# A change to a kernel

A Trainium2 kernel in raw Bass for eight cores. Each change is traced through the code before it is run; then its result is given, and at the end why.

## The inputs

From the reference program:

~~~python
kernel_name = 'mk_seq_postln_d1_jaxref_2048_a7640d'
def setup_inputs(seed: int = 0):
    np.random.seed(seed)
    _w = jnp.asarray
    def _L0_attn_setup():
        import jax, jax.numpy as jnp
        import numpy as np
        B, S, D, H = (2, 2048, 2048, 16)
        HD = D // H
        key = jax.random.key(seed)
        kx, kq, kk, kv, ko = jax.random.split(key, 5)
        scale = 1.0 / np.sqrt(D)
        return {'x': jax.random.normal(kx, (B, S, D), dtype=jnp.float32), 'wq': jax.random.normal(kq, (D, D), dtype=jnp.float32) * scale, 'wk': jax.random.normal(kk, (D, D), dtype=jnp.float32) * scale, 'wv': jax.random.normal(kv, (D, D), dtype=jnp.float32) * scale, 'wo': jax.random.normal(ko, (D, D), dtype=jnp.float32) * scale}
    _L0_attn_in = _L0_attn_setup()
    def _L0_ffn_setup():
        import jax, jax.numpy as jnp
        import numpy as np
        RANK = 64
        SCALING = 1.0 / RANK
        TEMPERATURE = 1.0
        key = jax.random.key(seed)
        k_x, k_a, k_b, k_w = jax.random.split(key, 4)
        B_, S, D = (4, 2048, 2048)
        E, R, O = (8, RANK, 2048)
        x = jax.random.normal(k_x, (B_, S, D), dtype=jnp.float32)
        A = jax.random.normal(k_a, (E, R, D), dtype=jnp.float32) * (1.0 / np.sqrt(D))
        Bw = jax.random.normal(k_b, (E, O, R), dtype=jnp.float32) * 0.02
        Wr = jax.random.normal(k_w, (E, D), dtype=jnp.float32) * (1.0 / np.sqrt(D))
        br = jnp.zeros((E,), dtype=jnp.float32)
        return {'x': x, 'A': A, 'B': Bw, 'Wr': Wr, 'br': br}
    _L0_ffn_in = _L0_ffn_setup()
    _d = {
        "L0_attn_x": _L0_attn_in["x"],
        "L0_attn_wq": _L0_attn_in["wq"],
        "L0_attn_wk": _L0_attn_in["wk"],
        "L0_attn_wv": _L0_attn_in["wv"],
        "L0_attn_wo": _L0_attn_in["wo"],
        "L0_ffn_A": _L0_ffn_in["A"],
        "L0_ffn_B": _L0_ffn_in["B"],
        "L0_ffn_Wr": _L0_ffn_in["Wr"],
        "L0_ffn_br": _L0_ffn_in["br"],
    }
    _x0 = _d["L0_attn_x"]
    _d["L0_attn_x"] = jax.random.normal(jax.random.fold_in(jax.random.key(seed), 1), (4, 4096, 2048), dtype=_x0.dtype)
    del _x0
    return _d
~~~

## The kernel

This version passes the check below. Lines that stand in the diff are not repeated here, as marked.

~~~python
import numpy as np
import ml_dtypes
import concourse.bass as bass
import concourse.mybir as mybir
from concourse.bass_utils import run_bass_kernel_spmd
F32 = mybir.dt.float32
BF16 = mybir.dt.bfloat16
AF = mybir.ActivationFunctionType
ALU = mybir.AluOpType
AX = mybir.AxisListType
D = 2048
S = 4096
NQ = 2048
H = 16
HD = 128
NE = 8
RK = 64
EPS = 1e-5
def dap(t, off, dims):
    return bass.AP(t, off, [list(d) for d in dims])
def build_nc():
    nc = bass.Bass("TRN2", target_bir_lowering=False)
    xch = nc.dram_tensor("xch", [8, 128, 8192], F32, kind="ExternalInput")
    xres = nc.dram_tensor("xres", [4, 128, 8192], F32, kind="ExternalInput")
    wh = nc.dram_tensor("wh", [H, 128, 6144], F32, kind="ExternalInput")
    woch = nc.dram_tensor("woch", [4, 128, 8192], F32, kind="ExternalInput")
    ATd = nc.dram_tensor("ATd", [128, 16 * NE * RK], F32, kind="ExternalInput")
    BTd = nc.dram_tensor("BTd", [128, 4 * D], F32, kind="ExternalInput")
    WrTd = nc.dram_tensor("WrTd", [128, 16 * NE], F32, kind="ExternalInput")
    brb = nc.dram_tensor("brb", [128, NE], F32, kind="ExternalInput")
    identd = nc.dram_tensor("identd", [128, 128], BF16, kind="ExternalInput")
    y = nc.dram_tensor("y", [NQ, D], F32, kind="ExternalOutput")
    xbf = nc.dram_tensor("xbf", [8, 4, 128, 2048], BF16)
    adram = nc.dram_tensor("adram", [H, 128, NQ], BF16)
    from contextlib import ExitStack
    ctx = ExitStack()
    e = ctx.enter_context
    big1 = e(nc.sbuf_tensor("big1", [128, 32768], BF16))
    big2 = e(nc.sbuf_tensor("big2", [128, 32768], BF16))
# ... lines 40 to 51 stand in the diff
    obuf = [big3[:, 24576 + i * 4096:24576 + (i + 1) * 4096].bitcast(F32) for i in range(2)]
    ost = [e(nc.sbuf_tensor(f"ost{i}", [128, 512], BF16)) for i in range(2)]
    negm = e(nc.sbuf_tensor("negm", [128, 12], F32))
    negM = e(nc.sbuf_tensor("negM", [128, 4], F32))
    lsum = e(nc.sbuf_tensor("lsum", [128, 12], F32))
# ... lines 57 to 64 stand in the diff
    lgts = e(nc.sbuf_tensor("lgts", [128, 16], F32))
    wrtb = e(nc.sbuf_tensor("wrtb", [128, 128], BF16))
    brs = e(nc.sbuf_tensor("brs", [128, NE], F32))
# ... lines 68 to 74 stand in the diff
    psT = e(nc.psum_tensor("psT", [128, 2048], BF16))
    psE = e(nc.psum_tensor("psE", [128, 1024], F32))
    def sem(name):
        return e(nc.semaphore("s_" + name))
    sLd, sLdG = sem("ld"), sem("ldg")
    sW0, sW = sem("w0"), [sem("wa"), sem("wb")]
    sX, sXS = [sem("x0"), sem("x1")], [sem("xs0"), sem("xs1")]
# ... lines 82 to 110 stand in the diff
    for i in range(8):
        c_item[("xr" if i % 2 else "wo", i // 2)] = (i % 3, 16 * (i // 3 + 1))
    def x1T_block(mc, qt):
        base = (mc % 4) * 2048 + qt * 128
        return B_[mc // 4][:, base:base + 128]
    def vch_router(qt):
        return 14 + 4 * qt + (7 if qt >= 8 else 0)
    def sch_router(qt):
        return 3 + qt + (1 if qt >= 8 else 0)
    with nc.Block() as block:
# ... lines 121 to 134 stand in the diff
            eng.dma_start(wrtb[:, :], WrTd.ap()[:, :]).then_inc(sLdG, 16)
            for p in range(2):
                eng.wait_ge(sXS[p], 64)
            for hp in range(1, H):
# ... lines 139 to 152 stand in the diff
                eng.dma_start(B_[i][:, 0:heads * 2048],
                              dap(adram, 4 * i * 128 * NQ, [[NQ, 128], [128 * NQ, heads], [1, NQ]])
                              ).then_inc(sB[i], 16)
            for i in range(8):
                slot, g = i % 3, i // 2
                if i == 0:
                    eng.wait_ge(sAV, NG - 4)
                elif i < 3:
                    eng.wait_ge(sAV, NG)
                elif (i - 3) % 2 == 0:
                    eng.wait_ge(sOP, 16 * ((i - 3) // 2 + 1))
                else:
                    eng.wait_ge(sR1, 16 * ((i - 3) // 2 + 1))
                eng.dma_start(C_[slot][:, :], (xres if i % 2 else woch).ap()[g, :, :]).then_inc(sC[slot], 16)
            eng.wait_ge(sOP, 64)
            eng.dma_start(C_[0][:, :], ATd.ap()[:, :]).then_inc(sWF, 16)
            eng.wait_ge(sR1, 64)
            eng.dma_start(C_[1][:, :], BTd.ap()[:, :]).then_inc(sBC, 16)
        @block.sync
        def _(eng):
            for i, (dst, src) in enumerate(((identb, identd), (brs, brb))):
# ... lines 174 to 217 stand in the diff
                    eng.wait_ge(sOUT, 16 * qt)
                eng.dma_start(y.ap()[qt * 128:(qt + 1) * 128, :], obuf[qt % 2]).then_inc(sOUT, 16)
# ... lines 220 to 250 stand in the diff
                    mm = eng.matmul(psS[:, (s % 2) * 1024 + j * 512:(s % 2) * 1024 + (j + 1) * 512],
                                    QB[h % 2][:, r * 128:(r + 1) * 128],
# ... lines 253 to 285 stand in the diff
                eng.wait_ge(sB[i], 16)
            for gq in range(64):
                g, qt, half = gq // 16, gq % 16, gq % 2
                if qt == 0:
                    eng.wait_ge(sC[c_item[("wo", g)][0]], c_item[("wo", g)][1])
                if gq > 1:
                    eng.wait_ge(sR1, gq - 1)
                for dc in range(16):
                    mm = eng.matmul(psD[:, half * 512:(half + 1) * 512],
                                    B_[dc // 4][:, (dc % 4) * 2048 + qt * 128:(dc % 4) * 2048 + (qt + 1) * 128],
# ... lines 296 to 304 stand in the diff
                    eng.wait_ge(sLdG, 16)
                    eng.wait_ge(sLd, 32)
                if qt > 1:
# ... lines 308 to 327 stand in the diff
                        eng.wait_ge(sX2, yi - 1)
                    for pair in range(4):
                        mm = eng.matmul(psE[:, (yi % 2) * 512:(yi % 2 + 1) * 512],
                                        C_[2][:, pair * 2048 + qt * 128:pair * 2048 + (qt + 1) * 128],
                                        C_[1][:, pair * 2048 + oc * 512:pair * 2048 + (oc + 1) * 512],
                                        start=(pair == 0), stop=(pair == 3))
                    mm.then_inc(sYY, 1)
# ... lines 335 to 354 stand in the diff
                b = (R % 3) * 4
                eng.wait_ge(sN, R + 1)
                eng.activation(fch[:, b:b + 4], negm[:, b:b + 4], AF.Exp, scale=np.float32(-1.0),
# ... lines 358 to 386 stand in the diff
                eng.activation(X[:, :], src, AF.Square, accum_out=stcol[:, col:col + 1]).then_inc(sSQ, 1)
            def deviation(lo, b, s2, vch):
                eng.wait_ge(sVCH, vch)
                eng.activation(stcol[:, b + lo:b + lo + 8], stcol[:, s2 + lo:s2 + lo + 8], AF.Sqrt,
                               bias=np.float32(EPS)).then_inc(sSCH, 1)
            for qt in range(16):
                eng.wait_ge(sR1, 48 + qt + 1)
# ... lines 394 to 411 stand in the diff
                    deviation(0, 16, 48, vch_router(7) + 4 + 4)
            deviation(8, 16, 48, vch_router(15) + 4 + 4)
        @block.vector
        def _(eng):
            def maximum(s):
                R, c = s // 4, s % 4
                b = (R % 3) * 4
                eng.wait_ge(sS, s + 1)
                eng.reduce_max(negm[:, b + c:b + c + 1], psS[:, (s % 2) * 1024:(s % 2 + 1) * 1024],
                               axis=AX.X, negate=True).then_inc(sM, 1)
                if c == 3:
                    eng.wait_ge(sM, s + 1)
                    eng.tensor_reduce(negM[:, R % 3:R % 3 + 1], negm[:, b:b + 4], axis=AX.X,
                                      op=ALU.min).then_inc(sN, 1)
            def gains(R):
                b = (R % 3) * 4
                eng.wait_ge(sF, R + 1)
                eng.wait_ge(sE, 4 * R + 4)
                eng.tensor_mul(den[:, 0:4], fch[:, b:b + 4], lsum[:, b:b + 4]).then_inc(sDV, 1)
                eng.wait_ge(sDV, 3 * R + 1)
                eng.reduce_sum(den[:, 4:5], den[:, 0:4], axis=AX.X).then_inc(sDV, 1)
                eng.wait_ge(sDV, 3 * R + 2)
                eng.reciprocal(den[:, 5:6], den[:, 4:5]).then_inc(sDV, 1)
                eng.wait_ge(sDV, 3 * R + 3)
                eng.tensor_scalar(gch[:, b:b + 4], fch[:, b:b + 4], den[:, 5:6], None, ALU.mult).then_inc(sG, 1)
            def rescale(R, c):
# ... lines 438 to 446 stand in the diff
                    if c == 0:
                        gains(R)
                    elif c < 3:
                        rescale(R, 2 * c - 2)
                        rescale(R, 2 * c - 1)
# ... lines 452 to 457 stand in the diff
                eng.tensor_scalar(cols(a), cols(s1), float(1.0 / D), None, ALU.mult).then_inc(sVCH, 1)
                eng.tensor_scalar(cols(b), cols(s2), float(1.0 / D), None, ALU.mult).then_inc(sVCH, 1)
                eng.wait_ge(sVCH, vch + 2)
                eng.tensor_mul(cols(s1), cols(a), cols(a)).then_inc(sVCH, 1)
                eng.wait_ge(sVCH, vch + 3)
                eng.tensor_sub(cols(s2), cols(b), cols(s1)).then_inc(sVCH, 1)
                eng.wait_ge(sSCH, sch + 1)
                eng.reciprocal(cols(s1), cols(b)).then_inc(sVCH, 1)
                eng.wait_ge(sVCH, vch + 5)
                eng.tensor_mul(cols(b), cols(a), cols(s1)).then_inc(sVCH, 1)
                eng.wait_ge(sVCH, vch + 6)
                eng.tensor_scalar(cols(s2), cols(b), -1.0, None, ALU.mult).then_inc(sVCH, 1)
            for gq in range(64):
                g, qt, half = gq // 16, gq % 16, gq % 2
                sxr, cxr = c_item[("xr", g)]
                eng.wait_ge(sOP, gq + 1)
                if qt == 0:
                    eng.wait_ge(sC[sxr], cxr)
                eng.tensor_add(A_[qt][:, g * 512:(g + 1) * 512], psD[:, half * 512:(half + 1) * 512],
                               C_[sxr][:, qt * 512:(qt + 1) * 512]).then_inc(sR1, 1)
                if g == 3:
                    eng.wait_ge(sR1, 48 + qt + 1)
                    eng.reduce_sum(stcol[:, qt:qt + 1], A_[qt][:, :], axis=AX.X).then_inc(sST, 1)
                    if qt % 8 == 7:
                        eng.wait_ge(sST, qt + 1)
                        eng.wait_ge(sSQ, qt + 1)
                        ln_finalize(0, 16, 32, 48, qt - 7, 7 * (qt // 8), qt // 8)
            def write_y(qt, vch):
                eng.wait_ge(sVCH, vch)
                if qt > 1:
                    eng.wait_ge(sOUT, 16 * (qt - 1))
                eng.tensor_scalar(obuf[qt % 2], A_[qt][:, :], stcol[:, 32 + qt:33 + qt],
                                  stcol[:, 48 + qt:49 + qt], ALU.mult, ALU.add).then_inc(sN2, 1)
            for qt in range(16):
                eng.wait_ge(sVCH, 7 if qt < 8 else 14)
                eng.tensor_scalar(A_[qt][:, :], A_[qt][:, :], stcol[:, qt:qt + 1], stcol[:, 16 + qt:17 + qt],
                                  ALU.mult, ALU.add).then_inc(sN1, 1)
            for qt in range(16):
                hf, v0, s0 = qt % 2, vch_router(qt), sch_router(qt)
                lg8 = lgts[:, hf * 8:hf * 8 + 8]
                eng.wait_ge(sH, qt + 1)
                if qt == 0:
                    eng.wait_ge(sLd, 32)
                if qt >= 2:
                    eng.wait_ge(sSCH, sch_router(qt - 2))
                eng.tensor_add(lg8, psA[:, hf * 512:hf * 512 + 8], brs[:, :]).then_inc(sLG, 1)
                if qt >= 1:
                    eng.wait_ge(sSCH, sch_router(qt - 1))
                eng.wait_ge(sLG, qt + 1)
                eng.reduce_max(smf[:, 16:17], lg8, axis=AX.X, negate=True).then_inc(sVCH, 1)
                eng.reduce_max(smf[:, 17:18], lg8, axis=AX.X).then_inc(sVCH, 1)
                eng.wait_ge(sSCH, s0)
                eng.reciprocal(smf[:, 19:20], smf[:, 18:19]).then_inc(sVCH, 1)
                eng.tensor_scalar(smf[:, 8:16], lg8, smf[:, 17:18], None, ALU.is_ge).then_inc(sVCH, 1)
                eng.wait_ge(sVCH, v0 + 4)
                eng.tensor_scalar(coefT[:, qt * 8:(qt + 1) * 8], smf[:, 8:16], smf[:, 19:20],
# ... lines 514 to 520 stand in the diff
                                           coefT[:, qt * 8 + ex:qt * 8 + ex + 1], None, ALU.mult)
                ts.then_inc(sMK, 1)
                for oc in range(4):
                    yi = qt * 4 + oc
                    eng.wait_ge(sYY, yi + 1)
                    eng.scalar_tensor_tensor(A_[qt][:, oc * 512:(oc + 1) * 512],
                                             psE[:, (yi % 2) * 512:(yi % 2 + 1) * 512], 1.0 / 64.0,
                                             A_[qt][:, oc * 512:(oc + 1) * 512],
                                             ALU.mult, ALU.add).then_inc(sX2, 1)
                eng.wait_ge(sX2, 4 * (qt + 1))
                eng.reduce_sum(stcol[:, 32 + qt:33 + qt], A_[qt][:, :], axis=AX.X).then_inc(sST, 1)
                if qt == 7:
                    eng.wait_ge(sST, 24)
                    eng.wait_ge(sSQ, 24)
                    ln_finalize(32, 48, 0, 16, 0, v0 + 4, s0)
                if qt >= 8:
                    write_y(qt - 8, vch_router(8))
            eng.wait_ge(sST, 32)
            eng.wait_ge(sSQ, 32)
            ln_finalize(32, 48, 0, 16, 8, vch_router(15) + 4, sch_router(15))
            for qt in range(8, 16):
                write_y(qt, vch_router(15) + 4 + 7)
    ctx.close()
    return nc
_NC_CACHE = None
def _get_nc():
    global _NC_CACHE
    if _NC_CACHE is None:
        _NC_CACHE = build_nc()
    return _NC_CACHE
def columns(a, n):
    w = a.shape[1] // n
    return np.ascontiguousarray(a.reshape(16, 128, n, w).transpose(2, 1, 0, 3).reshape(n, 128, 16 * w))
def make_in_maps(L0_attn_x, L0_attn_wq, L0_attn_wk, L0_attn_wv, L0_attn_wo,
                 L0_ffn_A, L0_ffn_B, L0_ffn_Wr, L0_ffn_br):
    x = np.asarray(L0_attn_x, dtype=np.float32)
    per_head = [columns(np.asarray(w, np.float32).T, H) for w in (L0_attn_wk, L0_attn_wq, L0_attn_wv)]
    A = np.asarray(L0_ffn_A, np.float32).transpose(2, 0, 1).reshape(D, NE * RK)
    B = np.asarray(L0_ffn_B, np.float32).transpose(0, 2, 1).reshape(4, 128, D)
    shared = {
        "wh": np.ascontiguousarray(np.concatenate(per_head, axis=2)),
        "woch": columns(np.asarray(L0_attn_wo, np.float32).T, 4),
        "ATd": columns(A, 1)[0],
        "BTd": np.ascontiguousarray(B.transpose(1, 0, 2).reshape(128, 4 * D)),
        "WrTd": columns(np.asarray(L0_ffn_Wr, np.float32).T, 1)[0],
        "brb": np.ascontiguousarray(
            np.broadcast_to(np.asarray(L0_ffn_br, np.float32).reshape(1, NE), (128, NE))),
        "identd": np.eye(128, dtype=ml_dtypes.bfloat16),
    }
    in_maps = []
    for c in range(8):
        b, hf = c // 2, c % 2
        own = x[b, hf * NQ:(hf + 1) * NQ, :]
        oth = x[b, (1 - hf) * NQ:(2 - hf) * NQ, :]
        m = dict(shared)
        m["xch"] = columns(np.concatenate([own.T, oth.T], axis=1), 8)
        m["xres"] = columns(own, 4)
        in_maps.append(m)
    return in_maps
def kernel(**inputs):
    in_maps = make_in_maps(**inputs)
    nc = _get_nc()
    res = run_bass_kernel_spmd(nc, in_maps, core_ids=list(range(8)))
    out = np.empty((4, 4096, 2048), dtype=np.float32)
    for c in range(8):
        b, hf = c // 2, c % 2
        out[b, hf * NQ:(hf + 1) * NQ, :] = res.results[c]["y"]
    return out
~~~

## The check

Each version is built for the chip and then run in the instruction-level simulator with its race detector on. The run must end, and the outputs must be finite and agree with the reference within bounds. A version can fail by a data race, a semaphore race, a deadlock, NaN or inf, wrong values, a read of memory that it has not written, or a refusal by the build. The simulator fills memory that was never written with NaN and refuses most reads of bytes that still belong to an earlier tile. The race detector takes semaphore waits and drains, with what follows from them, as order. Queue order serves between TensorE's matmuls and transposes, except in the row-tile case below; on another engine it does not order a compute instruction's write after an earlier compute instruction's read, whatever the distance. It also counts as data races, when nothing orders them, two engines on one PSUM bank and 32-partition quadrant, reads included; two matmuls from different row tiles of one tiling mode into one bank and quadrant; and two Pool instructions in which different Q7 cores both read or both write the same 16 partitions, the cores being counted from each operand's start partition. A wait on an engine's compute instruction covers its earlier compute instructions. Most reads of SBUF or PSUM bytes last written under another tensor's name are refused, padding included.

## Change 1, to the kernel above

~~~diff
--- before.py
+++ after.py
@@ -40,12 +40,13 @@
     big3 = e(nc.sbuf_tensor("big3", [128, 32768], BF16))
     XB = [big1[:, i * 8192:(i + 1) * 8192] for i in range(2)]
     WB = [big1[:, 16384 + i * 6144:16384 + (i + 1) * 6144] for i in range(2)]
-    VT = big1[:, 28672:32768]
+    VT = [big1[:, 28672 + i * 512:28672 + (i + 1) * 512] for i in range(2)]
     PT = [big2[:, i * 16384:(i + 1) * 16384] for i in range(2)]
     KB = [big3[:, i * 10240:i * 10240 + 4096] for i in range(2)]
     VB = [big3[:, i * 10240 + 4096:i * 10240 + 8192] for i in range(2)]
     QB = [big3[:, i * 10240 + 8192:(i + 1) * 10240] for i in range(2)]
-    PB = [big3[:, 20480 + i * 4096:20480 + (i + 1) * 4096] for i in range(3)]
+    pb3 = e(nc.sbuf_tensor("pb3", [128, 4096], BF16))
+    PB = [big3[:, 20480 + i * 4096:20480 + (i + 1) * 4096] for i in range(3)] + [pb3[:, :]]
     A_ = [big2[:, i * 2048:(i + 1) * 2048] for i in range(16)]
     B_ = [big1[:, i * 8192:(i + 1) * 8192] for i in range(4)]
     C_ = [big3[:, i * 8192:(i + 1) * 8192] for i in range(3)]
@@ -57,8 +58,8 @@
     fch = e(nc.sbuf_tensor("fch", [128, 12], F32))
     gch = e(nc.sbuf_tensor("gch", [128, 12], F32))
     den = e(nc.sbuf_tensor("den", [128, 8], F32))
-    X = e(nc.sbuf_tensor("X", [128, 2048], BF16))
-    mh = e(nc.sbuf_tensor("mh", [128, 1024], BF16))
+    X = pb3[:, 0:2048]
+    mh = pb3[:, 2048:3072]
     coefT = e(nc.sbuf_tensor("coefT", [128, 128], F32))
     stcol = e(nc.sbuf_tensor("stcol", [128, 64], F32))
     smf = e(nc.sbuf_tensor("smf", [128, 32], F32))
@@ -68,7 +69,8 @@
     identb = e(nc.sbuf_tensor("identb", [128, 128], BF16))
     with nc.psum_tensor("psS", [128, 2048], F32) as psS, \
             nc.psum_tensor("psP", [128, 1024], F32) as psP, \
-            nc.psum_tensor("psO", [128, 1024], F32) as psO:
+            nc.psum_tensor("psO", [128, 512], F32) as psO, \
+            nc.psum_tensor("psQ", [128, 1024], BF16) as psQ:
         pass
     psA = e(nc.psum_tensor("psA", [128, 1024], F32))
     psD = e(nc.psum_tensor("psD", [128, 1024], F32))
@@ -82,29 +84,66 @@
     sPJ, sPE = sem("proj"), sem("projev")
     sS, sM, sE = sem("score"), sem("max"), sem("exp")
     sN, sF, sG, sDV, sRS = sem("negmax"), sem("factor"), sem("gain"), sem("den"), sem("scaled")
-    sT = [sem("pt%d" % j) for j in range(4)]
-    sV, sAV, sO = sem("vt"), sem("av"), sem("oev")
+    sTP, sTA, sTD = sem("turned"), sem("turnedA"), sem("turnedD")
+    sAV, sO = sem("av"), sem("oev")
     sOS = [sem("ost0"), sem("ost1")]
     sB = [sem("bl%d" % j) for j in range(4)]
     sC = [sem("c0"), sem("c1"), sem("c2")]
     sOP, sR1, sST, sSQ = sem("op"), sem("r1"), sem("st1"), sem("sq1")
     sVCH, sSCH, sN1 = sem("vch"), sem("sch"), sem("n1")
     sTX, sTXS = sem("tx"), sem("txes")
-    sTD = [sem("td%d" % qt) for qt in range(16)]
     sWF, sBC, sH, sLG, sCO, sMK = sem("wF"), sem("bc"), sem("h"), sem("lg"), sem("co"), sem("mk")
     sYY, sX2, sN2, sOUT = sem("yy"), sem("x2"), sem("n2"), sem("out")
     NSTEP = 64 * H
     NRB = 16 * H
     NG = 4 * H
-    LAG = 7
+    TLAG = 10
+    VLAG = TLAG + 17
+    TINY = float(2.0 ** -126)
+    jobs, job_no, bank_of, prev_user = [], {}, [], []
+    units = [[] for _ in range(H + 1)]
+    def add_job(item, bank):
+        p = len(jobs)
+        prev_user.append(max([q for q in range(max(0, p - 6), p) if bank_of[q] == bank], default=-1))
+        job_no[item] = p
+        jobs.append(item)
+        bank_of.append(bank)
+        return p
+    mm_jobs = 0
+    for hp in range(H):
+        for t in range(8):
+            for kind in (("K", "Q", "V") if t < 4 else ("K", "V")):
+                bank = mm_jobs % 2
+                mm_jobs += 1
+                back = (hp, t - 1) if t else (hp - 1, 7)
+                if kind == "V" and back[0] >= 0:
+                    q = add_job(("T",) + back, 1 - bank)
+                    p = add_job((kind, hp, t), bank)
+                    units[hp] += [(p, k) for k in range(8)] + [(q, 0)] + [(p, k) for k in range(8, 16)]
+                else:
+                    p = add_job((kind, hp, t), bank)
+                    units[hp] += [(p, k) for k in range(16)]
+    units[H] = [(add_job(("T", H - 1, 7), mm_jobs % 2), 0)]
+    def pass_of(p):
+        return jobs[p][1] + (jobs[p][0] == "T" and jobs[p][2] == 7)
+    def turn_units(s):
+        hp = s // 64 + 1
+        n = len(units[hp])
+        if hp == H:
+            return units[hp] if s % 64 == 6 else []
+        return [units[hp][u] for u in range(n) if u * 64 // n == s % 64]
+    def turn_jobs(s):
+        return [p for p, k in turn_units(s) if k == (15 if jobs[p][0] != "T" else 0)]
+    flips = [("x", 0, 0), ("x", 0, 1)]
+    for qt in range(16):
+        flips += [("x", qt + 1, 0), ("x", qt + 1, 1)] if qt < 15 else []
+        flips += [("m", qt, 0)]
+    flip_no = {item: n for n, item in enumerate(flips)}
+    AV_FIRST = [0, 0, 3] + [6 + 2 * i for i in range(14)]
+    def evac_count(i):
+        return (3 * (i // 4) + i % 4, i // 4 + 1)
     def x_scratch(t):
         return dap(xbf, t * 128 * 8192, [[2048, 128], [128 * 2048, 4], [1, 2048]])
-    def job(i):
-        return (i // 3, i % 3) if i < 12 else (4 + (i - 12) // 2, 2 * ((i - 12) % 2))
-    def k_job(t):
-        return 3 * t if t < 4 else 12 + 2 * (t - 4)
-    def v_job(t):
-        return 3 * t + 2 if t < 4 else 13 + 2 * (t - 4)
     def x_count(hp, t):
         return 16 * (4 * hp + t // 2 + 1)
     c_item = {}
@@ -121,14 +160,14 @@
         @block.gpsimd
         def _(eng):
             def weights(hp):
-                eng.wait_ge(sPJ, 20 * (hp - 1))
+                eng.wait_ge(sPJ, job_no[("V", hp - 2, 7)] + 1)
                 eng.dma_start(WB[hp % 2][:, :], wh.ap()[hp, :, :]).then_inc(sW[hp % 2], 16)
             eng.dma_start(WB[0][:, 0:2048], wh.ap()[0, :, 0:2048]).then_inc(sW0, 16)
             eng.dma_start(XB[0][:, :], xch.ap()[0, :, :]).then_inc(sX[0], 16)
             eng.dma_start(WB[0][:, 2048:6144], wh.ap()[0, :, 2048:6144]).then_inc(sW[0], 16)
             eng.dma_start(XB[1][:, :], xch.ap()[1, :, :]).then_inc(sX[1], 16)
             for t in range(2, 8):
-                eng.wait_ge(sPJ, v_job(t - 2) + 1)
+                eng.wait_ge(sPJ, job_no[("V", 0, t - 2)] + 1)
                 eng.wait_ge(sXS[t % 2], 16 * (t // 2))
                 eng.dma_start(XB[t % 2][:, :], xch.ap()[t, :, :]).then_inc(sX[t % 2], 16)
             eng.dma_start(WB[1][:, :], wh.ap()[1, :, :]).then_inc(sW[1], 16)
@@ -139,14 +178,11 @@
                 for t in range(8):
                     if hp + 1 < H and t == 2:
                         weights(hp + 1)
-                    prev = 20 * hp + v_job(t - 2) if t >= 2 else 20 * (hp - 1) + v_job(t + 6)
-                    eng.wait_ge(sPJ, prev + 1)
+                    eng.wait_ge(sPJ, job_no[("V", hp, t - 2) if t >= 2 else ("V", hp - 1, t + 6)] + 1)
                     eng.dma_start(XB[t % 2].rearrange("p (n f) -> p n f", n=4), x_scratch(t)).then_inc(sX[t % 2], 16)
-            eng.wait_ge(sPJ, 20 * H)
+            eng.wait_ge(sPJ, len(jobs))
             for i in range(4):
                 heads = 4 if i < 3 else 3
-                if i == 3:
-                    eng.wait_ge(sV, 128 * H)
                 last = 4 * (4 * i + heads) - 1
                 eng.wait_ge(sOS[0], 16 * ((last - 1) // 2 + 1))
                 eng.wait_ge(sOS[1], 16 * (last // 2 + 1))
@@ -174,44 +210,13 @@
                 if i:
                     eng.wait_ge(sLd, 16 * i)
                 eng.dma_start(dst[:, :], src.ap()[:, :]).then_inc(sLd, 16)
-            def v_piece(hp, t):
-                if t == 0 and hp >= 1:
-                    eng.wait_ge(sV, 128 * hp)
-                if t == 0 and hp >= 2:
-                    eng.wait_ge(sAV, 4 * (hp - 1))
-                eng.wait_ge(sPE, 20 * hp + v_job(t) + 1)
-                eng.dma_start_transpose(
-                    VB[hp % 2][:, t * 512:(t + 1) * 512].rearrange("p (n d) -> p n d", n=4),
-                    VT[:, t * 512:(t + 1) * 512]).then_inc(sV, 16)
             for t in range(8):
                 eng.wait_ge(sX[t % 2], x_count(0, t))
                 eng.dma_start(x_scratch(t), XB[t % 2].rearrange("p (n f) -> p n f", n=4)).then_inc(sXS[t % 2], 16)
-                if t >= 1:
-                    v_piece(0, t - 1)
-            v_piece(0, 7)
-            for R in range(NRB):
-                G, j, h, rr = R // 4, R % 4, R // 16, R % 16
-                eng.wait_ge(sRS, 4 * (R + 1))
-                if G >= 2:
-                    eng.wait_ge(sAV, G - 1)
-                if R >= 4:
-                    eng.wait_ge(sT[j], 16 * G)
-                eng.dma_start_transpose(
-                    PT[G % 2].rearrange("p (k q) -> p k q", k=32)[:, :, j * 128:(j + 1) * 128],
-                    PB[R % 3][:, :]).then_inc(sT[j], 16)
-                if h + 1 < H and rr >= 8:
-                    v_piece(h + 1, rr - 8)
-                Gs = G - 2
-                if j == 2 and 0 <= Gs < NG - 4:
-                    eng.wait_ge(sO, Gs + 1)
-                    eng.dma_start(adram.ap()[Gs // 4, :, (Gs % 4) * 512:(Gs % 4 + 1) * 512],
-                                  ost[Gs % 2][:, :]).then_inc(sOS[Gs % 2], 16)
-            for qt in range(16):
-                eng.wait_ge(sN1, qt + 1)
-                for bq in range(4):
-                    eng.dma_start_transpose(
-                        B_[bq].rearrange("p (m q) -> p m q", m=4)[:, :, qt * 128:(qt + 1) * 128],
-                        A_[qt][:, bq * 512:(bq + 1) * 512]).then_inc(sTD[qt], 16)
+            for G in range(NG - 4):
+                eng.wait_ge(sO, G + 1)
+                eng.dma_start(adram.ap()[G // 4, :, (G % 4) * 512:(G % 4 + 1) * 512],
+                              ost[G % 2][:, :]).then_inc(sOS[G % 2], 16)
             for qt in range(16):
                 eng.wait_ge(sN2, qt + 1)
                 if qt:
@@ -220,31 +225,39 @@
             eng.wait_ge(sOUT, 16 * 16)
         @block.tensor
         def _(eng):
-            def project(hp, n):
-                i, k = n // 16, n % 16
-                t, m = job(i)
-                p = 20 * hp + i
+            def project(p, k):
+                kind, hp, t = jobs[p]
+                bank = psP[:, bank_of[p] * 512:(bank_of[p] + 1) * 512]
                 if k == 0:
-                    if i == 0:
-                        if hp == 0:
-                            eng.wait_ge(sW0, 16)
-                        else:
-                            eng.wait_ge(sW[hp % 2], 16 * (hp // 2 + 1))
-                    if hp == 0 and i == 1:
+                    if p == 0:
+                        eng.wait_ge(sW0, 16)
+                    if p == 1:
                         eng.wait_ge(sW[0], 16)
-                    if m == 0:
+                    if hp >= 1 and (kind, t) == ("K", 0):
+                        eng.wait_ge(sW[hp % 2], 16 * (hp // 2 + 1))
+                    if kind == "K":
                         eng.wait_ge(sX[t % 2], x_count(hp, t))
-                    if p >= 2:
-                        eng.wait_ge(sPE, p - 1)
-                mm = eng.matmul(psP[:, (p % 2) * 512:(p % 2 + 1) * 512],
-                                WB[hp % 2][:, m * 2048 + k * 128:m * 2048 + (k + 1) * 128],
+                    if kind == "T":
+                        if p == job_no[("T", 0, 0)]:
+                            eng.wait_ge(sLd, 16)
+                        eng.wait_ge(sPE, job_no[("V", hp, t)] + 1)
+                    if prev_user[p] >= 0:
+                        eng.wait_ge(sPE, prev_user[p] + 1)
+                if kind == "T":
+                    for j in range(4):
+                        mm = eng.transpose(bank.bitcast(BF16)[:, j * 128:(j + 1) * 128],
+                                           VT[t % 2][:, j * 128:(j + 1) * 128], identb[:, :])
+                    mm.then_inc(sPJ, 1)
+                    return
+                m = "KQV".index(kind)
+                mm = eng.matmul(bank, WB[hp % 2][:, m * 2048 + k * 128:m * 2048 + (k + 1) * 128],
                                 XB[t % 2][:, k * 512:(k + 1) * 512], start=(k == 0), stop=(k == 15))
                 if k == 15:
                     mm.then_inc(sPJ, 1)
             def scores(s):
                 h, r, c = s // 64, (s % 64) // 4, s % 4
                 if s % 64 == 0:
-                    eng.wait_ge(sPE, 20 * h + k_job(7) + 1)
+                    eng.wait_ge(sPE, job_no[("K", h, 7)] + 1)
                 if s >= 2:
                     eng.wait_ge(sE, s - 1)
                 for j in range(2):
@@ -253,33 +266,44 @@
                                     KB[h % 2][:, c * 1024 + j * 512:c * 1024 + (j + 1) * 512],
                                     start=True, stop=True)
                 mm.then_inc(sS, 1)
-            def values(u):
-                G, v = u // 16, u % 16
-                if v == 0:
-                    for j in range(4):
-                        eng.wait_ge(sT[j], 16 * (G + 1))
+            def turned(i):
+                R, c = i // 4, i % 4
+                eng.wait_ge(sRS, i + 1)
+                if i >= 1:
+                    acts, dves = evac_count(i - 1)
+                    eng.wait_ge(sTA, acts)
+                    eng.wait_ge(sTD, dves)
+                for w in range(8):
+                    mm = eng.transpose(psQ[:, w * 128:(w + 1) * 128],
+                                       PB[R % 4][:, c * 1024 + w * 128:c * 1024 + (w + 1) * 128], identb[:, :])
+                mm.then_inc(sTP, 1)
+            def values(G, first, last):
+                if first == 0:
+                    eng.wait_ge(sTA, 12 * (G + 1))
+                    eng.wait_ge(sTD, 4 * (G + 1))
                     if G % 4 == 0:
-                        eng.wait_ge(sV, 128 * (G // 4 + 1))
-                    if G >= 2:
-                        eng.wait_ge(sO, G - 1)
-                for kt in (2 * v, 2 * v + 1):
-                    mm = eng.matmul(psO[:, (G % 2) * 512:(G % 2 + 1) * 512],
+                        eng.wait_ge(sPE, job_no[("T", G // 4, 7)] + 1)
+                    if G >= 1:
+                        eng.wait_ge(sO, G)
+                for kt in range(first, last):
+                    mm = eng.matmul(psO[:, :],
                                     VB[(G // 4) % 2][:, kt * 128:(kt + 1) * 128],
                                     PT[G % 2][:, kt * 512:(kt + 1) * 512],
                                     start=(kt == 0), stop=(kt == 31))
-                if v == 15:
+                if last == 32:
                     mm.then_inc(sAV, 1)
-            for n in range(320):
-                project(0, n)
-            for s in range(NSTEP):
-                scores(s)
-                if s >= 16 + LAG:
-                    values(s - 16 - LAG)
-                if s // 64 + 1 < H:
-                    for n in range(5 * (s % 64), 5 * (s % 64) + 5):
-                        project(s // 64 + 1, n)
-            for u in range(NSTEP - 16 - LAG, NSTEP):
-                values(u)
+            for p, k in units[0]:
+                project(p, k)
+            for s in range(NSTEP + VLAG):
+                if s < NSTEP:
+                    scores(s)
+                    for p, k in turn_units(s):
+                        project(p, k)
+                u = s - VLAG
+                if u >= 0 and AV_FIRST[u % 16] < AV_FIRST[u % 16 + 1]:
+                    values(u // 16, AV_FIRST[u % 16], AV_FIRST[u % 16 + 1])
+                if 0 <= s - TLAG < NSTEP:
+                    turned(s - TLAG)
             eng.wait_ge(sO, NG)
             eng.wait_ge(sE, NSTEP)
             for i in range(4):
@@ -296,9 +320,21 @@
                                     C_[c_item[("wo", g)][0]][:, dc * 512:(dc + 1) * 512],
                                     start=(dc == 0), stop=(dc == 15))
                 mm.then_inc(sOP, 1)
+            def x1_turned(qt):
+                eng.wait_ge(sN1, qt + 1)
+                for half in range(2):
+                    n = flip_no[("x", qt, half)]
+                    if n >= 2:
+                        eng.wait_ge(sTXS, n - 1)
+                    for w in range(8):
+                        mc = 8 * half + w
+                        mm = eng.transpose(psT[:, (n % 2) * 1024 + w * 128:(n % 2) * 1024 + (w + 1) * 128],
+                                           A_[qt][:, mc * 128:(mc + 1) * 128], identb[:, :])
+                    mm.then_inc(sTX, 1)
+            x1_turned(0)
             for qt in range(16):
                 hf = qt % 2
-                eng.wait_ge(sTD[qt], 64)
+                eng.wait_ge(sTXS, flip_no[("x", qt, 1)] + 1)
                 if qt == 0:
                     eng.wait_ge(sWF, 16)
                     eng.wait_ge(sBC, 16)
@@ -308,20 +344,22 @@
                     eng.wait_ge(sMK, qt - 1)
                     eng.wait_ge(sLG, qt - 1)
                 for mc in range(16):
-                    eng.matmul(psD[:, hf * 512:(hf + 1) * 512], x1T_block(mc, qt),
-                               C_[0][:, mc * 512:(mc + 1) * 512], start=(mc == 0), stop=(mc == 15))
+                    mm = eng.matmul(psD[:, hf * 512:(hf + 1) * 512], x1T_block(mc, qt),
+                                    C_[0][:, mc * 512:(mc + 1) * 512], start=(mc == 0), stop=(mc == 15))
+                for mc in range(16):
                     mm = eng.matmul(psA[:, hf * 512:hf * 512 + 8], x1T_block(mc, qt),
                                     wrtb[:, mc * 8:(mc + 1) * 8], start=(mc == 0), stop=(mc == 15))
                 mm.then_inc(sH, 1)
+                if qt < 15:
+                    x1_turned(qt + 1)
                 eng.wait_ge(sMK, qt + 1)
+                n = flip_no[("m", qt, 0)]
+                eng.wait_ge(sTXS, n - 1)
                 for blk in range(4):
-                    n = 4 * qt + blk
-                    if n >= 2:
-                        eng.wait_ge(sTXS, n - 1)
-                    eng.transpose(psT[:, (n % 2) * 1024:(n % 2) * 1024 + 128],
-                                  mh[:, hf * 512 + blk * 128:hf * 512 + (blk + 1) * 128],
-                                  identb[:, :]).then_inc(sTX, 1)
-                eng.wait_ge(sTXS, 4 * (qt + 1))
+                    mm = eng.transpose(psT[:, (n % 2) * 1024 + blk * 128:(n % 2) * 1024 + (blk + 1) * 128],
+                                       mh[:, hf * 512 + blk * 128:hf * 512 + (blk + 1) * 128], identb[:, :])
+                mm.then_inc(sTX, 1)
+                eng.wait_ge(sTXS, n + 1)
                 for oc in range(4):
                     yi = qt * 4 + oc
                     if yi > 1:
@@ -335,20 +373,30 @@
         @block.scalar
         def _(eng):
             def evacuate(p):
-                hp, i = p // 20, p % 20
-                t, m = job(i)
-                dst = (KB[hp % 2], QB[hp % 2], VT)[m]
+                kind, hp, t = jobs[p]
+                bank = psP[:, bank_of[p] * 512:(bank_of[p] + 1) * 512]
                 eng.wait_ge(sPJ, p + 1)
-                if m == 2 and t == 0 and hp >= 1:
-                    eng.wait_ge(sV, 128 * hp)
-                eng.copy(dst[:, t * 512:(t + 1) * 512], psP[:, (p % 2) * 512:(p % 2 + 1) * 512]).then_inc(sPE, 1)
+                if kind == "T":
+                    eng.copy(VB[hp % 2][:, t * 512:(t + 1) * 512], bank.bitcast(BF16)[:, 0:512]).then_inc(sPE, 1)
+                elif kind == "V":
+                    eng.copy(VT[t % 2], bank).then_inc(sPE, 1)
+                else:
+                    dst = KB[hp % 2] if kind == "K" else QB[hp % 2]
+                    eng.copy(dst[:, t * 512:(t + 1) * 512], bank).then_inc(sPE, 1)
+            def place(i):
+                G, j, c = i // 16, (i // 4) % 4, i % 4
+                eng.wait_ge(sTP, i + 1)
+                if G >= 2:
+                    eng.wait_ge(sAV, G - 1)
+                eng.copy(PT[G % 2].bitcast(F32).rearrange("p (k q) -> p k q", k=32)[:, 8 * c:8 * c + 8, j * 64:(j + 1) * 64],
+                         psQ[:, :].bitcast(F32).rearrange("p (k q) -> p k q", k=8)).then_inc(sTA, 1)
             def exponent(s):
                 R, c = s // 4, s % 4
                 b = (R % 3) * 4
                 eng.wait_ge(sM, s + 1)
-                if c == 0 and R >= 3:
-                    eng.wait_ge(sT[(R - 3) % 4], 16 * ((R - 3) // 4 + 1))
-                eng.activation(PB[R % 3][:, c * 1024:(c + 1) * 1024], psS[:, (s % 2) * 1024:(s % 2 + 1) * 1024],
+                if c == 0 and R >= 4:
+                    eng.wait_ge(sTP, 4 * (R - 3))
+                eng.activation(PB[R % 4][:, c * 1024:(c + 1) * 1024], psS[:, (s % 2) * 1024:(s % 2 + 1) * 1024],
                                AF.Exp, bias=negm[:, b + c:b + c + 1],
                                accum_out=lsum[:, b + c:b + c + 1]).then_inc(sE, 1)
             def factors(R):
@@ -358,29 +406,29 @@
                                bias=negM[:, R % 3:R % 3 + 1]).then_inc(sF, 1)
             def output(G):
                 eng.wait_ge(sAV, G + 1)
-                src = psO[:, (G % 2) * 512:(G % 2 + 1) * 512]
+                src = psO[:, :]
                 if G >= NG - 4:
-                    if G == NG - 4:
-                        eng.wait_ge(sV, 128 * H)
                     eng.copy(B_[3][:, 6144 + (G % 4) * 512:6144 + (G % 4 + 1) * 512], src).then_inc(sO, 1)
                 else:
                     if G >= 2:
                         eng.wait_ge(sOS[G % 2], 16 * (G // 2))
                     eng.copy(ost[G % 2][:, :], src).then_inc(sO, 1)
-            for p in range(20):
-                evacuate(p)
-            for s in range(NSTEP):
-                exponent(s)
-                if s % 4 == 3:
-                    factors(s // 4)
-                if s // 64 + 1 < H:
-                    for i in range(20):
-                        if (16 * i + 15) // 5 == s % 64:
-                            evacuate(20 * (s // 64 + 1) + i)
-                if s >= 16 + LAG and (s - LAG) % 16 == 15:
-                    output((s - LAG) // 16 - 1)
-            for G in range((NSTEP - 1 - LAG) // 16 - 1 + ((NSTEP - 1 - LAG) % 16 == 15), NG):
-                output(G)
+            for p in range(len(jobs)):
+                if pass_of(p) == 0:
+                    evacuate(p)
+            for s in range(NSTEP + VLAG + 1):
+                i = s - 1 - TLAG
+                if 0 <= i < NSTEP and i % 4 != 0:
+                    place(i)
+                if s >= VLAG + 16 and (s - VLAG) % 16 == 0:
+                    output((s - VLAG) // 16 - 1)
+                if 1 <= s <= NSTEP:
+                    for p in turn_jobs(s - 1):
+                        evacuate(p)
+                if s < NSTEP:
+                    exponent(s)
+                    if s % 4 == 3:
+                        factors(s // 4)
             def square_sum(col, src, n):
                 if n:
                     eng.wait_ge(sSQ, n)
@@ -394,18 +442,29 @@
                 square_sum(16 + qt, A_[qt][:, :], qt)
                 if qt % 8 == 7:
                     deviation(qt - 7, 48, 16, 7 * (qt // 8) + 4)
+            def x1_place(qt):
+                for half in range(2):
+                    n = flip_no[("x", qt, half)]
+                    eng.wait_ge(sTX, n + 1)
+                    eng.copy(big1[:, half * 16384:(half + 1) * 16384].rearrange("p (m q) -> p m q", m=8)
+                             [:, :, qt * 128:(qt + 1) * 128],
+                             psT[:, (n % 2) * 1024:(n % 2 + 1) * 1024].rearrange("p (m q) -> p m q", m=8)
+                             ).then_inc(sTXS, 1)
+            x1_place(0)
             for qt in range(16):
                 lg8 = lgts[:, (qt % 2) * 8:(qt % 2) * 8 + 8]
                 eng.wait_ge(sVCH, vch_router(qt) + 2)
                 eng.activation(smf[:, 0:8], lg8, AF.Exp, bias=smf[:, 16:17],
                                accum_out=smf[:, 18:19]).then_inc(sSCH, 1)
-                for blk in range(4):
-                    n = 4 * qt + blk
-                    if n == 0:
-                        eng.wait_ge(sR1, 48)
-                    eng.wait_ge(sTX, n + 1)
-                    eng.copy(C_[2][:, blk * 2048 + qt * 128:blk * 2048 + (qt + 1) * 128],
-                             psT[:, (n % 2) * 1024:(n % 2) * 1024 + 128]).then_inc(sTXS, 1)
+                if qt < 15:
+                    x1_place(qt + 1)
+                n = flip_no[("m", qt, 0)]
+                if qt == 0:
+                    eng.wait_ge(sR1, 48)
+                eng.wait_ge(sTX, n + 1)
+                eng.copy(C_[2].rearrange("p (b q) -> p b q", b=4)[:, :, qt * 128:(qt + 1) * 128],
+                         psT[:, (n % 2) * 1024:(n % 2) * 1024 + 512].rearrange("p (b q) -> p b q", b=4)
+                         ).then_inc(sTXS, 1)
                 eng.wait_ge(sX2, 4 * (qt + 1))
                 square_sum(48 + qt, A_[qt][:, :], 16 + qt)
                 if qt == 7:
@@ -438,9 +497,19 @@
                 b = (R % 3) * 4
                 if c == 0:
                     eng.wait_ge(sG, R + 1)
-                p = PB[R % 3][:, c * 1024:(c + 1) * 1024]
-                eng.tensor_scalar(p, p, gch[:, b + c:b + c + 1], None, ALU.mult).then_inc(sRS, 1)
+                p = PB[R % 4][:, c * 1024:(c + 1) * 1024]
+                eng.tensor_scalar(p, p, gch[:, b + c:b + c + 1], TINY, ALU.mult, ALU.max).then_inc(sRS, 1)
+            def place(i):
+                G, j, c = i // 16, (i // 4) % 4, i % 4
+                eng.wait_ge(sTP, i + 1)
+                if G >= 2:
+                    eng.wait_ge(sAV, G - 1)
+                eng.tensor_copy(PT[G % 2].bitcast(F32).rearrange("p (k q) -> p k q", k=32)[:, 8 * c:8 * c + 8, j * 64:(j + 1) * 64],
+                                psQ[:, :].bitcast(F32).rearrange("p (k q) -> p k q", k=8)).then_inc(sTD, 1)
             for s in range(NSTEP):
+                i = s - 1 - TLAG
+                if i >= 0 and i % 4 == 0:
+                    place(i)
                 maximum(s)
                 R, c = s // 4 - 1, s % 4
                 if R >= 0:
@@ -452,6 +521,9 @@
             gains(NRB - 1)
             for c in range(4):
                 rescale(NRB - 1, c)
+            for i in range(NSTEP - 1 - TLAG, NSTEP):
+                if i % 4 == 0:
+                    place(i)
             def ln_finalize(s1, s2, a, b, lo, vch, sch):
                 def cols(base):
                     return stcol[:, base + lo:base + lo + 8]
@@ -514,7 +586,7 @@
                                   None, ALU.mult).then_inc(sCO, 1)
                 eng.wait_ge(sCO, qt + 1)
                 if qt >= 2:
-                    eng.wait_ge(sTXS, 4 * (qt - 1))
+                    eng.wait_ge(sTXS, flip_no[("m", qt - 2, 0)] + 1)
                 for ex in range(NE):
                     ts = eng.tensor_scalar(mh[:, hf * 512 + ex * 64:hf * 512 + (ex + 1) * 64],
                                            psD[:, hf * 512 + ex * 64:hf * 512 + (ex + 1) * 64],
~~~

### Trace

1. Hunks, in order.
 - VT becomes two 512-column slots in big1. PB gains a fourth buffer, pb3, and X and mh become slices of pb3.
 - psO shrinks to 512 F32; psQ is a new [128,1024] BF16 tensor.
 - Semaphores sT, sV and the sTD list go; sTP, sTA and a scalar sTD arrive. A job table (`jobs`, `prev_user`, `units`) and `flips` arrive.
 - gpsimd: waits are recomputed from `job_no`.
 - sync: every DMA transpose is removed.
 - tensor: T jobs, `turned`, a new `values` schedule, `x1_turned`.
 - scalar: `evacuate` gains a T branch; `place` and `x1_place` are new.
 - vector: `place`, TINY with `ALU.max`, and the mh wait.

2. Space. SBUF bytes per partition: three bigs 196608, pb3 8192, two ost 2048. The small ones (negm, lsum, fch, gch 48 each; negM 16; den 32; coefT 512; stcol 256; smf 128; lgts 64; wrtb 256; brs 32; identb 256) total 1744. The sum is 208592 against about 212992, leaving 4400. PSUM: psS 4 banks, psP 2, psO 1, psQ 1, exactly 8. The later psA, psD, psT and psE reuse them at 2 each. It fits.

3. Job order. For t<4 the order is K(b), Q(1-b), T(1-b), V(b); for t≥4 it is K(b), T(b), V(1-b). V runs k 0–7, then T, then V 8–15, so T increments sPJ before V and has the lower number. sPJ therefore counts in p order, and so does sPE. In these orders T's `prev_user` is Q or K, and the next K's is T. T also waits `sPE` for V(hp,t). No psP bank is rewritten before its evacuation.

4. VT slots: V(t+2) evacuates into the slot that T(t) reads. T(t) precedes V(t+1) completing, and V(t+2)'s evacuation waits a later sPJ. At a head boundary T(h,7) reads VT[1] at unit 40 of the next pass, and V(h+1,1) writes VT[1] afterwards. Closed.

5. VB reuse: T(hp,t) writes VB[hp%2] with no sAV wait. Is head hp-2 still reading?
 - Take base = 64(hp-1). The last group, G=4(hp-2)+3, has the steps base+11 to base+26.
 - A pass has 328 units. T(hp,0) is unit 89, so 89·64//328 = 17. It writes kt 0–3.
 - AV_FIRST reads kt 0–2 at v=1 and kt 3–5 at v=2, that is by base+13.
 - T(hp,1) is unit 138, step 26, writing kt 4–7, read by base+14. Later T's fall after base+26.
 The evacuation waits sPJ of a transpose that follows those matmuls on TensorE, and that wait covers them. Ordered, though without a named semaphore.

6. Can PE and ACT block each other? PE step s does scores, projects, values, then turned(s-10). ACT step s does place(s-11), output, the jobs finished in step s-1, then exponent(s).
 - The tightest projection is K after T, or T after K or Q: 9 units, 9·64/328 = 1.76, so at least one step later. ACT evacuates it before exponent of that step.
 - `turned(i)` at step i+10 needs place(i-1), which is first in ACT or DVE step i+10. That engine's earlier work needs nothing on TensorE later than scores(i+9).
 - output(G) at ACT step 27+16(G+1) needs the AV finishing at PE step 27+16G+15.
 - values(G+1) starts one PE step after that output.
 No cycle.

7. Turned counts. i%4==0 goes to DVE, the rest to ACT. `evac_count(0)`=(0,1), (3)=(3,1), (4)=(3,2). turned(1) waits sTA≥0, which is trivially met. values(G) waits sTA 12(G+1) and sTD 4(G+1): 16 evacuations. For G=63 these are 768 and 256, the totals. The DVE tail takes i=1016 and 1020; its loop ended at i=1012. None is missed or doubled.

8. PT overwrite: place waits `sAV` G-1, which is values(G-2). For G=2 that is sAV≥1, reached at PE step 42; place(32) is DVE step 43. Closed. psQ has one bank, and turned(i) waits for the read of i-1, so PE, ACT and DVE never meet there.

9. PB has four slots while lsum, negm, fch and gch keep three. exponent(R) now waits only for turns of R-4 (`sTP` 4(R-3)). Is lsum of R-3 still being read?
 - gains(R-3) stands at DVE step 4R-8, before maximum(4R), whose sM exponent awaits. That covers it.
 - negm: maximum(4R) waits sS, scores(4R) waited sE for exponent(4R-2), after factors(R-3).
 - gch: gains(R) waits sDV 3R+3, from an instruction after rescale(R-3) on DVE.
 All three are ordered.

10. The F32 pair copy. place moves two BF16 as one F32. Layout: PT column kt·512+j·128 with kt=8c+w is row 8c+w, F32 columns j·64; psQ as [8,64] matches. A high half of zero would make the word subnormal. `TINY` = 2^-126 with max keeps every BF16 normal, and the weights are finite and at most about 1, so no NaN pattern arises. F32 reads and SBUF writes are legal for ACT and DVE. The transposes write BF16 from BF16 in even contiguous runs, the form in which the Trainium skill's PSUM page says each element lands at its own address.

11. V transposes: V is [d, token], block j gives tokens at VB column t·512+j·128, so kt=4t+j as `values` reads. values for head h waits sPE of T(h,7), issued at step 64h+7 (966 for the last), before 64h+28. identb: the first T waits sLd 16, and the second sLd DMA is issued only after 16.

12. DMA side. XB reload waits V(hp,t-2), the last reader of that slot. weights(hp) waits V(hp-2,7). B_ loads wait sPJ len(jobs), covering reads of XB, WB and VT. The removed sV wait for B_[3] columns 6144+ guarded big1 30720 upward, which VT (28672–29696) no longer touches. C_[0] waits sAV 60, when head 14 is done with VB[0]. sync still stores 60 groups in order, each on sO.

13. Flips: x0 is 0,1; x1 is 2,3; m0 is 4; x2 is 5,6; m1 is 7; the last m15 is 47. PE and ACT follow this order. Flip n waits sTXS n-1, freeing its psT bank. x1_place lands at big1 mc·2048+qt·128, as `x1T_block` reads, and its writes follow all output-projection matmuls through sTX. For m0, ACT also waits sR1 48 before C_[2], whose last xres is g=2.

14. mh: the DVE write at qt≥2 waits m(qt-2)'s evacuation, which follows PE's read. X and mh occupy disjoint bytes of pb3, whose last reads by `turned` lie before sAV 64. scalar_tensor_tensor rewrites A_[qt] after sYY, later on PE than x1_turned(qt). Splitting the psD and psA matmuls leaves one sH after both.

15. Weighing: no suspicion survived. The riskiest new access is the VB write by T(hp,0) while head hp-2 is still multiplying, closed by `eng.wait_ge(sPJ, p + 1)` on a transpose issued four steps after the last read of kt 3. Some doubt remains for rules on the bitcast copies. The forecast is a pass.

Verdict before the run: it passes the check (chance of passing: 88 in 100).

### Result

The version passed the check. It also gave the right result on a Trainium2 chip.

## Why change 1 passed

A near version failed with a data race:

~~~text
PsumBankConflict: PSUM bank conflict (core 0): Activation READ(psT) and the earlier PE WRITE(psT) both use PSUM bank 3, partitions 0-31, and nothing orders them: the earlier instruction is PE instruction #19010 and engine Activation is only synchronized with PE instructions through #19009.
Prior Instruction I-24690 :  PE Matmult out=[dt.bfloat16@psT_set+512:[[1024, 128], [1, 128]]] in=[dt.bfloat16@identb_set:[[128, 128], [1, 128]], dt.bfloat16@pb3_set+2176:[[4096, 128], [1, 128]]] start_tensor_calc=True stop_tensor_calc=True is_transpose=True tile_size=(128, 128) tile_position=(0, 0)  update:S[s_tx]++1
[cut]
~~~

From that version to this one (the hunks that bear on the fault; 7 others are left out):

~~~diff
--- before.py
+++ after.py
@@ -73,8 +73,7 @@
             nc.psum_tensor("psQ", [128, 1024], BF16) as psQ:
         pass
-    psA = e(nc.psum_tensor("psA", [128, 512], F32))
+    psA = e(nc.psum_tensor("psA", [128, 1024], F32))
     psD = e(nc.psum_tensor("psD", [128, 1024], F32))
-    psT = e(nc.psum_tensor("psT", [128, 1024], BF16))
-    psX = e(nc.psum_tensor("psX", [128, 2048], BF16))
+    psT = e(nc.psum_tensor("psT", [128, 2048], BF16))
     psE = e(nc.psum_tensor("psE", [128, 1024], F32))
     def sem(name):
@@ -350,12 +354,11 @@
                     x1_turned(qt + 1)
                 eng.wait_ge(sMK, qt + 1)
+                n = flip_no[("m", qt, 0)]
+                eng.wait_ge(sTXS, n - 1)
                 for blk in range(4):
-                    n = 4 * qt + blk
-                    if n >= 2:
-                        eng.wait_ge(sTXS, n - 1)
-                    eng.transpose(psT[:, (n % 2) * 512:(n % 2) * 512 + 128],
-                                  mh[:, hf * 512 + blk * 128:hf * 512 + (blk + 1) * 128],
-                                  identb[:, :]).then_inc(sTX, 1)
-                eng.wait_ge(sTXS, 4 * (qt + 1))
+                    mm = eng.transpose(psT[:, (n % 2) * 1024 + blk * 128:(n % 2) * 1024 + (blk + 1) * 128],
+                                       mh[:, hf * 512 + blk * 128:hf * 512 + (blk + 1) * 128], identb[:, :])
+                mm.then_inc(sTX, 1)
+                eng.wait_ge(sTXS, n + 1)
                 for oc in range(4):
                     yi = qt * 4 + oc
@@ -455,11 +459,11 @@
                 if qt < 15:
                     x1_place(qt + 1)
-                for blk in range(4):
-                    n = 4 * qt + blk
-                    if n == 0:
-                        eng.wait_ge(sR1, 48)
-                    eng.wait_ge(sTX, n + 1)
-                    eng.copy(C_[2][:, blk * 2048 + qt * 128:blk * 2048 + (qt + 1) * 128],
-                             psT[:, (n % 2) * 512:(n % 2) * 512 + 128]).then_inc(sTXS, 1)
+                n = flip_no[("m", qt, 0)]
+                if qt == 0:
+                    eng.wait_ge(sR1, 48)
+                eng.wait_ge(sTX, n + 1)
+                eng.copy(C_[2].rearrange("p (b q) -> p b q", b=4)[:, :, qt * 128:(qt + 1) * 128],
+                         psT[:, (n % 2) * 1024:(n % 2) * 1024 + 512].rearrange("p (b q) -> p b q", b=4)
+                         ).then_inc(sTXS, 1)
                 eng.wait_ge(sX2, 4 * (qt + 1))
                 square_sum(48 + qt, A_[qt][:, :], 16 + qt)
~~~

The tightest place is `psT`, now shared by the x1 flips and the mh flips. Each half, `(n % 2) * 1024` BF16, is 2 KiB, one whole bank. One numbering, `flip_no`, fixes which half a flip uses. TensorE waits `sTXS` to n-1 before refilling a half, and ScalarE waits `eng.wait_ge(sTX, n + 1)` before reading. While ScalarE reads flip n, TensorE may write only flip n+1, in the other bank.

The near version had `psT` as [128, 1024] BF16: 2048 bytes, a single bank. Its halves at `(n % 2) * 512` were separate bytes of that bank. The wait `sTXS` to n-1, which `if n >= 2` skips for the first two blocks, let TensorE write block n while ScalarE still copied block n-1. The message shows this: the PE transpose writes `psT_set+512`, the odd half, from `pb3_set+2176`, which is mh block 1, and Activation, synchronized only through #19009, reads `psT` in bank 3. The read's half is cut from the message; likely it is block 0 at offset 0.

The deciding rule is on the PSUM skill page and in the check: two engines conflict by bank and 32-partition quadrant, whatever the bytes. The skill page reports measured collisions on trn2 for TensorE writes against ScalarE reads. The near version on a chip: not run. `psA` is likewise back to `hf * 512`, two banks.

The trace in hindsight. The forecast was right. Step 13 decided it: "Flip n waits sTXS n-1, freeing its psT bank", with flips 0,1 / 2,3 / 4 / 5,6 / 7 up to 47 recounted as 48 flips. Step 2's "psT and psE reuse them at 2 each" gives the two banks that this rests on, though step 13 never says that each half fills one.

The sums recounted hold: 208592 bytes, 328 units a pass, T(hp,0) at unit 89 and step 17, 768 and 256 evacuations.

Step 15 ranked the VB write as riskiest; the neighbouring run puts the near miss at `psT`. The doubt over "the bitcast copies" is settled: the build, the simulator and the chip run accept them.

To carry over. When a PSUM tensor is split into alternating halves on the same partitions for TensorE to write while ScalarE reads, compute each half in bytes and check that it starts its own 2 KiB bank; a wait that frees only the half two flips back is enough only then.
